# A change to a kernel

A Trainium2 kernel in Tile. Each change is traced through the code before it is run; then its result is given, and at the end why.

## The inputs

From the reference program:

~~~python
kernel_name = 'mk_macaron_d4_jaxref_r8_4f9ed2'
~~~

The reference program's inputs, by name, type and shape:

~~~text
L0_attn_x: float32 [4, 256, 256]
L0_attn_w_qkv: float32 [256, 768]
L0_attn_w_out: float32 [256, 256]
L0_attn_ln_scale: float32 [16]
L0_attn_ln_bias: float32 [16]
L0_ffn_lut: float32 [16]
L0_ffn_gate_idx: int32 [688, 256]
L0_ffn_up_idx: int32 [688, 256]
L0_ffn_down_idx: int32 [256, 688]
L1_attn_freqs: float32 [256, 32, 2]
L1_attn_wq_w: float32 [2048, 256]
L1_attn_wq_b: float32 [2048]
L1_attn_wkv_a_w: float32 [64, 256]
L1_attn_wkv_b_w: float32 [4096, 64]
L1_attn_norm_w: float32 [64]
L1_attn_out_w: float32 [256, 2048]
L1_attn_out_b: float32 [256]
L1_ffn_W_router: float32 [256, 8]
L1_ffn_We_gate: float32 [8, 256, 176]
L1_ffn_We_up: float32 [8, 256, 176]
L1_ffn_We_down: float32 [8, 176, 256]
L1_ffn_Ws_gate: float32 [256, 352]
L1_ffn_Ws_up: float32 [256, 352]
L1_ffn_Ws_down: float32 [352, 256]
L2_attn_Wq: float32 [256, 2048]
L2_attn_Wk: float32 [256, 2048]
L2_attn_Wv: float32 [256, 2048]
L2_attn_Wa: float32 [256, 16]
L2_attn_ba: float32 [16]
L2_attn_Wb: float32 [256, 16]
L2_attn_bb: float32 [16]
L2_attn_Wg: float32 [256, 2048]
L2_attn_Wo: float32 [2048, 256]
L2_attn_qcw: float32 [2048, 4]
L2_attn_qcb: float32 [2048]
L2_attn_kcw: float32 [2048, 4]
L2_attn_kcb: float32 [2048]
L2_attn_vcw: float32 [2048, 4]
L2_attn_vcb: float32 [2048]
L2_attn_ln_w: float32 [128]
L2_attn_ln_b: float32 [128]
L2_ffn_gate_w: float32 [64, 256]
L2_ffn_gate_up_proj: float32 [64, 256, 192]
L2_ffn_down_proj: float32 [64, 96, 256]
L2_ffn_shared_gate_w: float32 [192, 256]
L2_ffn_shared_up_w: float32 [192, 256]
L2_ffn_shared_down_w: float32 [256, 192]
L3_attn_wq: float32 [256, 256]
L3_attn_wk: float32 [256, 64]
L3_attn_wv: float32 [256, 64]
L3_attn_wo: float32 [256, 256]
L3_attn_wiq: float32 [256, 16]
L3_attn_wik: float32 [256, 16]
L3_attn_cwa: float32 [16]
L3_attn_cwb: float32 [16]
L3_ffn_w_up_q: int32 [1024, 256]
L3_ffn_w_up_scale: float32 [1024, 4]
L3_ffn_b_up: float32 [1024]
L3_ffn_w_up_lora_a: float32 [256, 16]
L3_ffn_w_up_lora_b: float32 [16, 1024]
L3_ffn_w_down_q: int32 [256, 1024]
L3_ffn_w_down_scale: float32 [256, 16]
L3_ffn_b_down: float32 [256]
L3_ffn_w_down_lora_a: float32 [1024, 16]
L3_ffn_w_down_lora_b: float32 [16, 256]
~~~

## The kernel

This version passes the check below. Parts that the changes do not touch are left out, as marked.

~~~python
from contextlib import ExitStack, contextmanager
from types import SimpleNamespace
import numpy as np
import concourse.bass as bass
import concourse.tile as tile
from concourse import mybir
F32 = mybir.dt.float32
I32 = mybir.dt.int32
U32 = mybir.dt.uint32
AF = mybir.ActivationFunctionType
ALU = mybir.AluOpType
AX = mybir.AxisListType
PSUM = bass.MemoryType.PSUM
DRAM = bass.MemoryType.DRAM
P = 128
B, S, D = 4, 256, 256
T = B * S
NT = T // P
KC = D // P
HALF = 512
SLOT = 4096
NEG = -1.0e30
def _constants():
    parts, at, n = [], {}, 0
    def put(name, a):
        nonlocal n
        a = np.ascontiguousarray(a, dtype=np.float32).reshape(P, -1)
        at[name] = (n, n + a.shape[1])
        parts.append(a)
        n += a.shape[1]
    p = np.arange(P)
    col = np.arange(P)
    put("ident", np.eye(P))
    put("before", (p[:, None] < col[None, :]))
    put("ones", np.ones((P, P)))
    put("iota", np.tile(np.arange(64.0), (P, 1)))
    put("trash", (64 * 64 + p)[:, None])
    tri = np.where(col[None, :] <= p[:, None], 0.0, NEG)
    put("causal", np.concatenate([tri, tri, np.zeros((P, P))], 1))
    pos = np.arange(S, dtype=np.float32).reshape(2, P).T
    inv = (1.0 / 10000.0 ** (np.arange(0, 16, 2, dtype=np.float32) / np.float32(16))).astype(np.float32)
    ang = (pos[:, :, None] * inv).astype(np.float32)
    c, s = np.cos(ang), np.sin(ang)
    put("cos_h", np.concatenate([c, c], 2))
    put("sin_h", np.concatenate([-s, s], 2))
    put("cos_p", np.stack([c, c], 3))
    put("sin_p", np.stack([-s, s], 3))
    blk = (np.arange(2)[None, :, None] * 8 + p[:, None, None] // 16) == np.arange(16)
# ... lines 49 to 61 stand in the diff
class Maker:
    def __init__(self, tc, io, ctx):
        self.tc, self.nc, self.io = tc, tc.nc, io
        nc = self.nc
        pool = lambda name, bufs, **kw: ctx.enter_context(tc.tile_pool(name=name, bufs=bufs, **kw))
        self.const = pool("const", 1)
        self.resid = pool("resid", 1)
        self.turn = 0
        self.ident = self.table(self.const, "ident")
        self.eps5 = self.const.tile([P, 1], F32, name="eps5")
# ... lines 72 to 77 left out
        self.xT = [self.resid.tile([P, KC, HALF], F32, name=f"xT{h}") for h in range(2)]
    def table(self, pool, name):
        a, b = CONST_AT[name]
        t = pool.tile([P, b - a], F32, name=f"t_{name}", bufs=1)
        self.nc.sync.dma_start(out=t, in_=self.io.consts[:, a:b])
        return t
    @contextmanager
    def banks(self, mm, tr, acc):
        assert mm + tr + acc <= 8
        with ExitStack() as ctx:
            pool = lambda name, bufs: ctx.enter_context(self.tc.tile_pool(name=name, bufs=bufs, space=PSUM))
            self.psum, self.pacc = pool("psum", mm), pool("pacc", acc)
            self.ptr = pool("ptr", tr) if tr else None
            yield
    def mm_bank(self):
        return self.psum.tile([P, 512], F32, name="mmb")
    def tr_bank(self):
        if self.ptr is None:
            return self.mm_bank()
        return self.ptr.tile([P, 512], F32, name="trb")
# ... lines 98 to 101 left out
        t = self.wts.tile([P, SLOT], F32, name="slot")
        return t[:, :n]
    def mm(self, out, pairs, **kw):
        last = len(pairs) - 1
        for i, (a, b) in enumerate(pairs):
            self.nc.tensor.matmul(out=out, lhsT=a, rhs=b, start=i == 0, stop=i == last, **kw)
    def tr(self, out, in_):
        n = in_.shape[0]
        self.nc.tensor.transpose(out, in_, self.ident[:n, :n])
    def copy(self, out, in_):
        self.turn ^= 1
        if self.turn:
            self.nc.vector.tensor_copy(out, in_)
        else:
            self.nc.scalar.copy(out, in_)
    def xk(self, k, t):
        return self.xT[t // 4][:, k, (t % 4) * P : (t % 4 + 1) * P]
    def row_bcast(self, pool, ap, n, name):
        t = pool.tile([P, n], F32, name=name)
        self.nc.sync.dma_start(out=t, in_=ap.partition_broadcast(P))
        return t
    def norm(self, keep=None):
        nc, tc = self.nc, self.tc
        with tc.tile_pool(name="norm", bufs=2) as wk:
            mv = wk.tile([P, NT, 2], F32, name="mv")
            for t in range(NT):
                st = wk.tile([P, 6], F32, name="st")
                nc.vector.bn_stats(st, self.x[t])
                nc.vector.bn_aggr(mv[:, t, :], st)
            sd = wk.tile([P, NT], F32, name="sd")
            nc.scalar.activation(sd, mv[:, :, 1], AF.Sqrt, bias=self.eps5)
            rs = wk.tile([P, NT], F32, name="rs")
            nc.vector.reciprocal(rs, sd)
            for t in range(NT):
                xn = keep[t] if keep is not None else wk.tile([P, D], F32, name="xn", bufs=3)
                nc.vector.tensor_scalar(xn, self.x[t], mv[:, t, 0:1], rs[:, t : t + 1], ALU.subtract, ALU.mult)
                tb = self.tr_bank()
                for k in range(KC):
                    self.tr(tb[:, k * P : (k + 1) * P], xn[:, k * P : (k + 1) * P])
                self.copy(
                    self.xT[t // 4][:, :, (t % 4) * P : (t % 4 + 1) * P],
                    tb[:, : KC * P].rearrange("p (k t) -> p k t", k=KC),
                )
    def gated(self, wk, half, wg, wu, sizes, name):
        nc = self.nc
        h = wk.tile([P, len(sizes), HALF], F32, name=name)
        for f, n in enumerate(sizes):
            g, u = self.mm_bank(), self.mm_bank()
            self.mm(g[:n], [(wg(k, f), self.xT[half][:, k, :]) for k in range(KC)])
            self.mm(u[:n], [(wu(k, f), self.xT[half][:, k, :]) for k in range(KC)])
            sg = wk.tile([P, HALF], F32, name="sg")
            nc.scalar.activation(sg[:n], g[:n], AF.Silu)
            nc.vector.tensor_tensor(h[:n, f, :], sg[:n], u[:n], ALU.mult)
# ... lines 155 to 174 stand in the diff
    s = m.slot(2 * 688 * 2)
    w.g = s[:, : 2 * 688].rearrange("p (k o) -> p k o", k=2)
    w.u = s[:, 2 * 688 :].rearrange("p (k o) -> p k o", k=2)
    s = m.slot(2 * 768 + 2 * 256 + 6 * 256)
    w.qkv = s[:, : 2 * 768].rearrange("p (k o) -> p k o", k=2)
    w.o = s[:, 2 * 768 : 2 * 1024].rearrange("p (k o) -> p k o", k=2)
    w.d = s[:, 2 * 1024 :].rearrange("p (f o) -> p f o", f=6)
    with m.tc.tile_pool(name="l0w", bufs=1) as wk:
        lut = m.row_bcast(wk, io.L0_ffn_lut, 16, "lut")
        idx = []
        for name in ("gate", "up"):
# ... lines 186 to 190 left out
            idx.append(t.rearrange("p c d -> p (c d)"))
        t = wk.tile([P, 2, 688], I32, name="idx_down")
        nc.sync.dma_start(out=t, in_=io.L0_ffn_down_idx.rearrange("(c p) d -> p c d", p=P))
        idx.append(t.rearrange("p c d -> p (c d)"))
        nc.sync.dma_start(out=w.qkv, in_=io.L0_attn_w_qkv.rearrange("(k p) o -> p k o", p=P))
        nc.sync.dma_start(out=w.o, in_=io.L0_attn_w_out.rearrange("(k p) o -> p k o", p=P))
        nat = []
        for n, t in enumerate(idx):
            width = t.shape[1]
            a = wk.tile([P, width], F32, name=f"nat{n}")
            for c in range(16):
# ... lines 202 to 204 left out
                e = wk.tile([P, 1536], F32, name="one", bufs=2)
                nc.vector.tensor_scalar(e[:, :width], t, float(c), lut[:, c : c + 1], ALU.is_equal, ALU.mult)
                nc.vector.tensor_tensor(a, a, e[:, :width], ALU.add)
            nat.append(a)
        for a, out in ((nat[0], w.g), (nat[1], w.u)):
            a = a.rearrange("p (c d) -> p c d", c=6)
            for k in range(KC):
                for c0, n in ((0, 4), (4, 2)):
                    tb = m.tr_bank()
                    for c in range(c0, c0 + n):
                        r = P if c < 5 else 48
                        m.tr(tb[:, (c - c0) * P : (c - c0) * P + r], a[:r, c, k * P : (k + 1) * P])
# ... lines 217 to 219 left out
        for f in range(6):
            r = P if f < 5 else 48
            tb = m.tr_bank()
            for c in range(2):
                m.tr(tb[:r, c * P : (c + 1) * P], a[:, c, f * P : f * P + r])
            m.copy(w.d[:r, f, :], tb[:r, :256])
    return w
def l0_ffn(m, w):
    m.norm()
    sizes = [P] * 5 + [48]
    with m.tc.tile_pool(name="l0f", bufs=2) as wk:
        for half in range(2):
# ... lines 232 to 242 left out
def l0_attn(m, w):
    nc, io = m.nc, m.io
    m.norm()
    with m.tc.tile_pool(name="l0a", bufs=2) as wk:
        sc = m.row_bcast(wk, io.L0_attn_ln_scale, 16, "sc")
        bi = m.row_bcast(wk, io.L0_attn_ln_bias, 16, "bi")
        cos, sin = (m.table(wk, n).rearrange("p (i d) -> p i d", i=2) for n in ("cos_h", "sin_h"))
        heads = lambda a: a.unsqueeze(1).to_broadcast([P, 32, 16])
        dims = lambda a: a.unsqueeze(2).to_broadcast([P, 32, 16])
        for b in range(B):
            qT = wk.tile([P, 4, S], F32, name="qT")
            kT = wk.tile([P, 4, S], F32, name="kT")
            v1 = [wk.tile([P, 16, 17], F32, name=f"v1_{i}") for i in range(2)]
            for i in range(2):
                t = 2 * b + i
                qk, v = m.mm_bank(), m.mm_bank()
                m.mm(qk, [(m.xk(k, t), w.qkv[:, k, :512]) for k in range(KC)])
                m.mm(v[:, :256], [(m.xk(k, t), w.qkv[:, k, 512:]) for k in range(KC)])
# ... lines 261 to 267 left out
                for a, z in ((0, 8), (8, 0)):
                    nc.vector.tensor_tensor(
                        sw[:, :, a : a + 8], raw[:, :, z : z + 8],
                        sin[:, i, a : a + 8].unsqueeze(1).to_broadcast([P, 32, 8]), ALU.mult,
                    )
                nc.vector.tensor_tensor(r, r, sw, ALU.add)
                mean = wk.tile([P, 32], F32, name="mean")
                nc.vector.tensor_reduce(mean, r, AX.X, ALU.add)
                nc.vector.tensor_scalar(mean, mean, 1.0 / 16, None, ALU.mult)
                nc.vector.tensor_tensor(r, r, dims(mean), ALU.subtract)
                sq = wk.tile([P, 32, 16], F32, name="sq")
                nc.scalar.activation(sq, r, AF.Square)
                var = wk.tile([P, 32], F32, name="var")
                nc.vector.tensor_reduce(var, sq, AX.X, ALU.add)
                sd = wk.tile([P, 32], F32, name="sd")
                nc.scalar.activation(sd, var, AF.Sqrt, bias=m.eps5, scale=1.0 / 16)
# ... lines 284 to 287 left out
                pad = wk.tile([P, 32, 32], F32, name="pad")
                nc.gpsimd.memset(pad[:, :, 16:], 0.0)
                nc.vector.tensor_tensor(pad[:, :, :16], r, heads(bi), ALU.add)
                pad = pad.rearrange("p h d -> p (h d)")
                for n, out in ((0, qT), (1, kT)):
                    tb = m.tr_bank()
                    for g in range(4):
                        m.tr(tb[:, g * P : (g + 1) * P], pad[:, (n * 4 + g) * P : (n * 4 + g + 1) * P])
                    m.copy(out[:, :, i * P : (i + 1) * P], tb.rearrange("p (g t) -> p g t", g=4))
            outs = [m.acc_bank() for _ in range(2)]
            for h in range(16):
                g, rows = h // 4, slice(32 * (h % 4), 32 * (h % 4) + 16)
                s = m.mm_bank()
                kh, qh = kT[rows, g, :], qT[rows, g, :]
# ... lines 302 to 331 left out
def router(m, wk, wr, experts, keep):
# ... lines 333 to 336 left out
    wide = lambda a: a.unsqueeze(2).to_broadcast([P, NT, experts])
# ... lines 338 to 351 left out
    at = wk.tile([P, NT, keep], F32, name="r_at")
# ... lines 353 to 355 left out
    nc, io = m.nc, m.io
# ... lines 357 to 373 left out
def l1_ffn(m, w):
    nc = m.nc
    m.norm()
    with m.tc.tile_pool(name="l1f", bufs=2) as wk:
        val, at = router(m, wk, w.r, 8, 2)
# ... lines 379 to 385 left out
        for half in range(2):
# ... lines 387 to 418 left out
def l1_attn_weights(m):
    nc, io = m.nc, m.io
# ... lines 421 to 430 left out
    with m.tc.tile_pool(name="l1w", bufs=2) as wk:
# ... lines 432 to 504 left out
def l1_attn(m, w):
    nc = m.nc
    m.norm()
    scale = float(np.float32(1.0) / np.sqrt(np.float32(128)))
    with m.tc.tile_pool(name="l1a", bufs=2) as wk:
# ... lines 510 to 513 left out
        for t in range(NT):
# ... lines 515 to 518 left out
            sq = wk.tile([P, 64], F32, name="sq")
# ... lines 520 to 522 left out
        nc.scalar.activation(sd, ss, AF.Sqrt, bias=m.eps6, scale=1.0 / 64)
# ... lines 524 to 530 left out
        for b in range(B):
            half, at = b // 2, (b % 2) * S
            v = [wk.tile([P, 2048], F32, name=f"v{i}") for i in range(2)]
            for i in range(2):
                t = 2 * b + i
                for c in range(4):
                    vp = m.mm_bank()
# ... lines 538 to 585 left out
def l2_ffn_weights(m):
    nc, io = m.nc, m.io
# ... lines 588 to 592 left out
    with m.tc.tile_pool(name="l2w", bufs=1) as wk:
# ... lines 594 to 615 left out
def l2_ffn(m, w):
    nc, io = m.nc, m.io
    E, K, CAP = 64, 6, 64
    with ExitStack() as ctx:
        pool = lambda name, bufs, **kw: ctx.enter_context(m.tc.tile_pool(name=name, bufs=bufs, **kw))
        one = pool("l2f1", 1)
# ... lines 622 to 626 left out
        m.norm(keep=xn)
        iota, trash = m.table(one, "iota"), m.table(one, "trash")
        place = one.tile([P, NT, E], F32, name="place")
        wt = one.tile([P, NT, K], F32, name="wt")
        rows = one.tile([P, NT * K], I32, name="rows")
        with m.tc.tile_pool(name="l2r", bufs=1) as wk:
            val, at = router(m, wk, w.r, E, K)
# ... lines 634 to 636 left out
            for k in range(K):
# ... lines 638 to 641 left out
                else:
                    nc.vector.tensor_tensor(sel, sel, eq, ALU.add)
                eqs.append(eq)
            before, ones = m.table(wk, "before"), m.table(wk, "ones")
# ... lines 646 to 648 left out
            for t in range(NT):
                m.mm(cnt[:, t * E : (t + 1) * E], [(before, sel[:, t, :]), (ones, run)])
                if t + 1 < NT:
                    nxt = wk.tile([P, E], F32, name="run", bufs=2)
                    nc.vector.tensor_tensor(nxt, run, sel[:, t, :], ALU.add)
                    run = nxt
            nc.vector.scalar_tensor_tensor(
                place, cnt.rearrange("p (t e) -> p t e", t=NT), 1.0, sel, ALU.add, ALU.mult
            )
            nc.vector.tensor_scalar(place, place, -1.0, None, ALU.add)
            pk = wk.tile([P, NT, K], F32, name="pk")
            for k in range(K):
                pr = wk.tile([P, NT, E], F32, name="pr", bufs=2)
                nc.vector.tensor_tensor(pr, eqs[k], place, ALU.mult)
                nc.vector.tensor_reduce(pk[:, :, k], pr, AX.X, ALU.add)
            kept = wk.tile([P, NT, K], F32, name="kept")
            nc.vector.tensor_scalar(kept, pk, float(CAP), None, ALU.is_lt)
            nc.vector.tensor_tensor(wt, val[:, :, :K], kept, ALU.mult)
            row = wk.tile([P, NT, K], F32, name="row")
            nc.vector.scalar_tensor_tensor(row, at, float(CAP), pk, ALU.mult, ALU.add)
            nc.vector.tensor_scalar(row, row, trash, None, ALU.subtract)
            nc.vector.tensor_tensor(row, row, kept, ALU.mult)
            nc.vector.tensor_scalar(row, row, trash, None, ALU.add)
            nc.vector.tensor_copy(rows, row.rearrange("p t k -> p (t k)"))
        wk = pool("l2f", 2)
        y = [one.tile([P, D], F32, name=f"y{t}") for t in range(NT)]
        for g in range(8):
# ... lines 676 to 685 left out
            acc = [m.acc_bank() for _ in range(KC)]
            for t in range(NT):
                hot = wk.tile([P, 8, CAP], F32, name="hot", bufs=3)
                nc.vector.tensor_tensor(
                    hot, place[:, t, 8 * g : 8 * g + 8].unsqueeze(2).to_broadcast([P, 8, CAP]),
                    iota.unsqueeze(1).to_broadcast([P, 8, CAP]), ALU.is_equal,
# ... lines 692 to 700 left out
            for q in range(2):
# ... lines 702 to 711 left out
                nc.scalar.activation(sg, hp[:, :, 0, :], AF.Silu)
# ... lines 713 to 724 left out
        for half in range(2):
            cols = lambda f: slice(f * 96, f * 96 + 96)
# ... lines 727 to 731 left out
        for t in range(NT):
            for k in range(K):
                got = wk.tile([P, D], F32, name="got", bufs=6)
                nc.gpsimd.indirect_dma_start(
                    out=got, out_offset=None, in_=eo,
                    in_offset=bass.IndirectOffsetOnAxis(ap=rows[:, t * K + k : t * K + k + 1], axis=0),
                )
                nc.vector.scalar_tensor_tensor(y[t], got, wt[:, t, k : k + 1], y[t], ALU.mult, ALU.add)
            m.add_to_x(t, y[t], 0.5)
def l2_attn_weights(m):
    nc, io = m.nc, m.io
    w = SimpleNamespace()
    w.ab = m.small.tile([P, KC, 32], F32, name="l2_ab")
    w.ba = m.small.tile([16, 1], F32, name="l2_ba")
# ... lines 746 to 749 left out
    nc.sync.dma_start(out=w.ba, in_=io.L2_attn_ba.unsqueeze(1))
    w.bb = m.row_bcast(m.small, io.L2_attn_bb, 16, "l2_bb")
    w.ln = m.small.tile([P, 2], F32, name="l2_ln")
    nc.sync.dma_start(out=w.ln[:, 0:1], in_=io.L2_attn_ln_w.unsqueeze(1))
    nc.sync.dma_start(out=w.ln[:, 1:2], in_=io.L2_attn_ln_b.unsqueeze(1))
    nc.vector.tensor_scalar(w.ln, w.ln, 0.5, None, ALU.mult)
    w.conv = m.small.tile([P, 3, 5, 16], F32, name="l2_conv")
    with m.tc.tile_pool(name="l2aw", bufs=1) as wk:
        tb = m.tr_bank()
        for i, n in enumerate("qkv"):
            taps = wk.tile([16, P, 4], F32, name=f"taps{i}")
            nc.sync.dma_start(out=taps, in_=getattr(io, f"L2_attn_{n}cw").rearrange("(h p) j -> h p j", h=16))
            bias = wk.tile([16, P], F32, name=f"bias{i}")
            nc.sync.dma_start(out=bias, in_=getattr(io, f"L2_attn_{n}cb").rearrange("(h p) -> h p", h=16))
            for j in range(5):
                at = (i * 5 + j) * 16
                m.tr(tb[:, at : at + 16], taps[:, :, j] if j < 4 else bias)
        m.copy(w.conv, tb[:, :240].rearrange("p (i j h) -> p i j h", i=3, j=5))
    return w
def l2_attn(m, w):
# ... lines 770 to 775 stand in the diff
        one = pool("l2a1", 1)
# ... lines 777 to 795 stand in the diff
                m.mm(ps[:16], [(w.ab[:, k, :16], m.xT[half][:, k, :]) for k in range(KC)])
                nc.scalar.activation(
                    aT[:, 2 * half : 2 * half + 2].rearrange("h b c t -> h (b c t)"), ps[:16], AF.Sigmoid, bias=w.ba
                )
            ps = m.mm_bank()
            for t in range(NT):
                m.mm(ps[:, t * 16 : t * 16 + 16], [(m.xk(k, t), w.ab[:, k, 16:]) for k in range(KC)])
            nc.vector.tensor_tensor(
                beta, ps[:, : NT * 16].rearrange("p (t h) -> p t h", t=NT),
                w.bb.unsqueeze(1).to_broadcast([P, NT, 16]), ALU.add,
# ... lines 806 to 808 left out
            rec = pre.tile([16, 2, 1024], F32, name="rec")
# ... lines 810 to 812 left out
            d0 = pre.tile([16, B, C], F32, name="d0")
            d1 = pre.tile([16, B, C], F32, name="d1")
            tot = pre.tile([16, B, C], F32, name="tot")
            nc.vector.tensor_copy(d0, aT[:, :, 1, :])
            nc.gpsimd.memset(d0[:, :, 0:1], 0.0)
            nc.gpsimd.memset(d1, 0.0)
            nc.vector.tensor_copy(d1[:, :, 0:1], aT[:, :, 1, 0:1])
            flat = lambda x: x.rearrange("h b t -> h (b t)")
            nc.vector.tensor_tensor_scan(flat(tot), flat(d0), flat(d1), 0.0, ALU.mult, ALU.add)
            second = lambda i: rec[:, :, 512 + 256 * i : 768 + 256 * i].rearrange("h x (b t) -> h x b t", b=2)
            by_half = tot.rearrange("h (x b) t -> h x b t", x=2)
            nc.gpsimd.memset(second(1)[:, :, :, 0:1], 1.0)
            for x in range(2):
                nc.vector.tensor_copy(second(0)[:, x], by_half[:, x])
# ... lines 827 to 922 stand in the diff
                    m.mm(xp[rows(q + 1), c, :], [(lt[rows(q), c, rows(q + 1)], inv[rows(q), 0, c, :])])
            x5 = wk.tile([P, G, 32], F32, name="x5")
            for q in (1, 3):
                nc.scalar.copy(x5[rows(q)], xp[rows(q)])
            for q in range(4):
# ... lines 928 to 933 stand in the diff
                m.mm(ip[rows(1), c, :], [(inv[rows(1), 1, c, :], x5[rows(1), c, :])])
                for q in (0, 2):
                    m.mm(ip[rows(q), c, :], [(x5[rows(q + 1), c, :], inv[rows(q + 1), 1, c, :])])
# ... lines 937 to 974 stand in the diff
                m.mm(ps[:, b], [(full[:, 2 * b, :], r0[:, b, :])])
            nc.scalar.copy(of_chunk(0), ps)
            yield
# ... lines 978 to 991 stand in the diff
                m.mm(ps[:, b], [(full[:, 2 * b + 1, :], r1[:, b, :])])
            nc.vector.tensor_copy(of_chunk(1), ps)
            yield
            op = m.acc_bank().rearrange("p (c d) -> p c d", c=G)
            for c in range(G):
                pairs = [(att[:, c, :], u[:, c, :])]
                if c % 2:
# ... lines 999 to 1008 stand in the diff
        def finish(half, g, wg, wo):
            while done.get((half, g), 0) < 4:
                yield
            o, sd = outs[half, g], sums[half, g]
            nc.scalar.activation(sd, sd, AF.Sqrt, bias=eps, scale=1.0 / P)
            nc.vector.reciprocal(sd, sd)
            for c in range(G):
                t = half * G + c
                z = wk.tile([P, 4, C], F32, name="z")
                nc.gpsimd.tensor_tensor(z, o[:, c], sd[:, c, :].unsqueeze(2).to_broadcast([P, 4, C]), ALU.mult)
                gp = m.mm_bank()
                for i in range(4):
                    m.mm(gp[:, i * C : (i + 1) * C], [(wg[:, k, i * C : (i + 1) * C], m.xk(k, t)) for k in range(KC)])
                th = wk.tile([P, 4 * C], F32, name="th")
                nc.scalar.activation(th, gp, AF.Tanh, scale=0.5)
                yield
                tb = m.tr_bank()
                for i in range(4):
                    m.tr(tb[:, i * C : (i + 1) * C], z[:, i, :])
                zT = wk.tile([P, 4 * C], F32, name="zT")
                nc.scalar.activation(zT, tb, AF.Identity, bias=w.ln[:, 1:2], scale=w.ln[:, 0:1])
                nc.vector.scalar_tensor_tensor(zT, th, 1.0, zT, ALU.add, ALU.mult)
                yield
                res = m.acc_bank()[:, :D]
# ... lines 1033 to 1055 stand in the diff
    s = m.slot(4096)
    w.up = s[:, :2048].rearrange("p (k f) -> p k f", k=KC)
    w.down = s[:, 2048:].rearrange("p (f d) -> p f d", f=8)
    w.ua = m.small.tile([P, KC, 16], F32, name="l3_ua")
    w.ub = m.small.tile([16, 1024], F32, name="l3_ub")
    w.da = m.small.tile([P, 8, 16], F32, name="l3_da")
    w.db = m.small.tile([17, D], F32, name="l3_db")
    w.bu = m.small.tile([P, 8], F32, name="l3_bu")
    nc.sync.dma_start(out=w.ua, in_=io.L3_ffn_w_up_lora_a.rearrange("(k p) r -> p k r", p=P))
    nc.sync.dma_start(out=w.ub, in_=io.L3_ffn_w_up_lora_b)
    nc.sync.dma_start(out=w.da, in_=io.L3_ffn_w_down_lora_a.rearrange("(f p) r -> p f r", p=P))
    nc.sync.dma_start(out=w.db[:16], in_=io.L3_ffn_w_down_lora_b)
    nc.sync.dma_start(out=w.db[16:17], in_=io.L3_ffn_b_down.unsqueeze(0))
    with m.tc.tile_pool(name="l3w", bufs=1) as wk:
        bu = wk.tile([8, P], F32, name="bu")
        nc.sync.dma_start(out=bu, in_=io.L3_ffn_b_up.rearrange("(f p) -> f p", p=P))
        tb = m.tr_bank()
        m.tr(tb[:, :8], bu)
        m.copy(w.bu, tb[:, :8])
        for name, rows, cols in (("up", 8, D), ("down", 2, 1024)):
            q = wk.tile([P, rows * cols // 64, 64], I32, name=f"q_{name}")
            sc = wk.tile([P, rows * cols // 64], F32, name=f"s_{name}")
            a = wk.tile([P, rows * cols // 64, 64], F32, name=f"w_{name}")
            nc.sync.dma_start(
                out=q.rearrange("p (c g) i -> p c (g i)", c=rows),
                in_=getattr(io, f"L3_ffn_w_{name}_q").rearrange("(c p) d -> p c d", p=P),
            )
            nc.sync.dma_start(
                out=sc.rearrange("p (c g) -> p c g", c=rows),
                in_=getattr(io, f"L3_ffn_w_{name}_scale").rearrange("(c p) g -> p c g", p=P),
            )
            nc.vector.scalar_tensor_tensor(
                a, q, -7.5, sc.unsqueeze(2).to_broadcast([P, rows * cols // 64, 64]), ALU.add, ALU.mult
            )
            a = a.rearrange("p (c g) i -> p c (g i)", c=rows)
            if name == "up":
                for k in range(KC):
                    for g in range(2):
                        tb = m.tr_bank()
                        for i in range(4):
                            m.tr(tb[:, i * P : (i + 1) * P], a[:, 4 * g + i, k * P : (k + 1) * P])
                        m.copy(w.up[:, k, g * 512 : (g + 1) * 512], tb)
            else:
                for g in range(4):
                    tb = m.tr_bank()
                    for i in range(4):
                        f, c = 2 * g + i // 2, i % 2
                        m.tr(tb[:, i * P : (i + 1) * P], a[:, c, f * P : (f + 1) * P])
                    m.copy(w.down[:, 2 * g : 2 * g + 2, :], tb.rearrange("p (f d) -> p f d", f=2))
    return w
def l3_ffn(m, w):
    nc = m.nc
    m.norm()
    with m.tc.tile_pool(name="l3f", bufs=2) as wk:
        for half in range(2):
            xh = m.xT[half]
            ps = m.mm_bank()
            m.mm(ps[:16], [(w.ua[:, k, :], xh[:, k, :]) for k in range(KC)])
            low = wk.tile([16, HALF], F32, name="low")
            m.copy(low, ps[:16])
            h = wk.tile([P, 8, HALF], F32, name="h")
            for f in range(8):
                fs = slice(f * P, (f + 1) * P)
                ps = m.mm_bank()
                m.mm(ps, [(w.up[:, k, fs], xh[:, k, :]) for k in range(KC)] + [(w.ub[:, fs], low)])
                nc.scalar.activation(h[:, f, :], ps, AF.Relu, bias=w.bu[:, f : f + 1])
# ... lines 1122 to 1126 left out
            for q in range(4):
                qs = slice(q * P, (q + 1) * P)
# ... lines 1129 to 1131 left out
def l3_attn_weights(m):
    nc, io = m.nc, m.io
    w = SimpleNamespace()
    s = m.slot(768 + 512)
    w.qkv = s[:, :768].rearrange("p (k f) -> p k f", k=KC)
    w.o = s[:, 768:].rearrange("p (k f) -> p k f", k=KC)
    for name, a, b in (("wq", 0, 256), ("wk", 256, 320), ("wv", 320, 384)):
        nc.sync.dma_start(out=w.qkv[:, :, a:b], in_=getattr(io, f"L3_attn_{name}").rearrange("(k p) f -> p k f", p=P))
    nc.sync.dma_start(out=w.o, in_=io.L3_attn_wo.rearrange("(k p) f -> p k f", p=P))
    w.c = m.small.tile([64, 2], F32, name="l3_c")
    for i, n in enumerate("ab"):
        for h in range(4):
            nc.sync.dma_start(out=w.c[16 * h : 16 * h + 16, i : i + 1], in_=getattr(io, f"L3_attn_cw{n}").unsqueeze(1))
    return w
def softmax(m, wk, e, src, scale, name):
    nc = m.nc
    p, g, n = src.shape
    wide = lambda a: a.unsqueeze(2).to_broadcast([p, g, n])
    st = wk.tile([p, g], F32, name=name + "_m")
    nc.vector.tensor_reduce(st, src, AX.X, ALU.max)
    nc.vector.tensor_tensor(e, src, wide(st), ALU.subtract)
    nc.scalar.activation(e, e, AF.Exp, scale=scale)
    sm = wk.tile([p, g], F32, name=name + "_s")
    nc.vector.tensor_reduce(sm, e, AX.X, ALU.add)
    nc.vector.reciprocal(sm, sm)
    nc.vector.tensor_tensor(e, e, wide(sm), ALU.mult)
def l3_attn(m, w):
    nc = m.nc
    m.norm()
    with m.tc.tile_pool(name="l3a1", bufs=1) as one, m.tc.tile_pool(name="l3a", bufs=2) as wk:
        cos, sin = (m.table(one, n).rearrange("p (i d r) -> p i d r", i=2, r=2) for n in ("cos_p", "sin_p"))
        block = m.table(one, "block").rearrange("p (i h s) -> p i h s", i=2, h=8)
        diag = m.table(one, "diag").rearrange("p (h s) -> p h s", h=8)
        cw = one.tile([64, 2, 4], F32, name="cw")
        for i in range(2):
            nc.vector.tensor_scalar(cw[:, i, :], diag[:64, :4, 0], w.c[:, i : i + 1], None, ALU.mult)
        both = one.tile([8, 4], F32, name="both")
        nc.vector.tensor_tensor(both, m.ident[:8, :4], m.ident[:8, 4:8], ALU.add)
        nc.vector.tensor_scalar(both, both, 0.5, None, ALU.mult)
        for b in range(B):
            qT = wk.tile([P, 2, S], F32, name="qT")
            kT = wk.tile([64, S], F32, name="kT")
            rot, raws = [], []
            for i in range(2):
                t = 2 * b + i
                ps = m.mm_bank()
                m.mm(ps[:, :384], [(m.xk(k, t), w.qkv[:, k, :]) for k in range(KC)])
# ... lines 1179 to 1182 left out
                for a in range(2):
                    wide = lambda x: x[:, i, :, a].unsqueeze(1).to_broadcast([P, 20, 8])
# ... lines 1185 to 1204 left out
            wt = wk.tile([P, 2, 4], F32, name="wt")
# ... lines 1206 to 1239 left out
            for i in range(2):
# ... lines 1241 to 1246 left out
                att = wk.tile([P, 16, 16], F32, name="att")
# ... lines 1248 to 1262 left out
def program(tc, io):
    with ExitStack() as ctx:
        m = Maker(tc, io, ctx)
        nc = m.nc
        slots = lambda: tc.tile_pool(name="wts", bufs=6)
        with tc.tile_pool(name="small2", bufs=1) as small2:
            with m.banks(4, 2, 2), slots() as m.wts:
# ... lines 1270 to 1273 left out
                with tc.tile_pool(name="small1", bufs=1) as m.small:
# ... lines 1275 to 1283 left out
            with m.banks(4, 2, 2), slots() as m.wts:
                l2_ffn(m, w)
                with tc.tile_pool(name="small3", bufs=1) as m.small:
# ... lines 1287 to 1296 left out
    io, arrays = SimpleNamespace(), {}
# ... lines 1298 to 1308 left out
    io.consts = give("consts", CONSTS)
    out = nc.dram_tensor("out_0_dram", (B, S, D), F32, kind="ExternalOutput").ap()
    io.out = out.rearrange("b s d -> (b s) d")
# ... lines 1312 to 1319 left out
~~~

## The check

Each version is built for the chip and then run in the instruction-level simulator with its race detector on. The run must end, and the outputs must be finite and agree with the reference within bounds. A version can fail by a data race, a semaphore race, a deadlock, NaN or inf, wrong values, a read of memory that it has not written, or a refusal by the build. The simulator fills memory that was never written with NaN and refuses most reads of bytes that still belong to an earlier tile. Tile gives a tile its slot at its first write; tiles of one tag take their slots in the order in which the code first writes them, while other ready work may be reordered; a deadlock over slots is found when the kernel is built.

## Change 1, to the kernel above

~~~diff
--- before.py
+++ after.py
@@ -49,13 +49,8 @@
     put("block", np.repeat(blk[:, :, None, :], 8, 2))
     put("diag", np.repeat(((p[:, None] // 16) == np.arange(8))[:, :, None], 16, 2))
     put("centre", np.eye(P) - 1.0 / P)
-    put("ident32", np.tile(np.eye(32), (4, 1)))
-    merge = np.zeros((P, 5, 2, 16))
-    for k in range(5):
-        w = 1 << k
-        mate = (p[:, None] % 32 // (2 * w)) == np.arange(16)[None, :] // w
-        odd = ((p // w) % 2 == 1)[:, None]
-        merge[:, k, 0], merge[:, k, 1] = mate & odd, mate & ~odd
+    odd = (p // 16 % 2 == 1)[:, None, None]
+    merge = np.broadcast_to(np.concatenate([odd, ~odd], 1), (P, 2, 16))
     put("merge", merge)
     return np.concatenate(parts, 1), at
 CONSTS, CONST_AT = _constants()
@@ -155,20 +150,23 @@
         return h
     def add_to_x(self, t, got, scale):
         self.nc.vector.scalar_tensor_tensor(self.x[t], got, scale, self.x[t], ALU.mult, ALU.add)
-def staggered(parts, width, apart):
-    parts, live, turn = iter(parts), [], apart
-    more = True
+def turns(parts, width, apart):
+    parts, live, turn, more = iter(parts), [], 0, True
     while more or live:
         if more and len(live) < width and (not live or turn >= apart):
-            part = next(parts, None)
-            more = part is not None
+            new = next(parts, None)
+            more = new is not None
             if more:
-                live.append(part)
+                live.append(new)
                 turn = 0
         turn += 1
         for g in list(live):
             if next(g, live) is live:
                 live.remove(g)
+        yield
+def staggered(parts, width, apart):
+    for _ in turns(parts, width, apart):
+        pass
 def l0_weights(m):
     nc, io = m.nc, m.io
     w = SimpleNamespace()
@@ -770,6 +768,7 @@
     nc, io = m.nc, m.io
     m.norm()
     C, G = P, 4
+    AHEAD = 10
     ident = m.ident
     with ExitStack() as ctx:
         pool = lambda name, bufs, **kw: ctx.enter_context(m.tc.tile_pool(name=name, bufs=bufs, **kw))
@@ -777,19 +776,18 @@
         centre = m.table(one, "centre")
         eps = one.tile([P, 1], F32, name="eps")
         nc.gpsimd.memset(eps, 1e-5 / P)
-        small = m.table(one, "ident32")
-        keep = one.tile([P, 5, 2, G, 16], mybir.dt.uint8, name="keep")
-        spare = [one.tile([P, G, 32], F32, name=f"spare{i}") for i in range(4)]
-        whole = [one.tile([P, G, C], F32, name=f"whole{i}") for i in range(4)]
+        keep = one.tile([P, 2, 32, 16], mybir.dt.uint8, name="keep")
+        tri = [one.tile([P, 1056], F32, name=f"tri{i}") for i in range(2)]
+        whole = [one.tile([P, G, C], F32, name=f"whole{i}") for i in range(3)]
         upper = [one.tile([64, G, 64], F32, name=f"upper{i}") for i in range(2)]
-        for t in spare + whole + upper:
+        for t in tri + whole + upper:
             nc.gpsimd.memset(t, 0.0)
         scr = pool("l2ad", 1, space=DRAM).tile([16, 2, 1024], F32, name="scr")
         beta = one.tile([P, NT, 16], F32, name="beta")
         with m.tc.tile_pool(name="l2a0", bufs=1) as pre:
-            merge = m.table(pre, "merge").rearrange("p (n i j) -> p n i j", n=5, i=2)
-            for c in range(G):
-                nc.gpsimd.tensor_copy(keep[:, :, :, c, :], merge)
+            merge = m.table(pre, "merge").rearrange("p (o j) -> p o j", o=2)
+            nc.gpsimd.tensor_copy(keep, merge.unsqueeze(2).to_broadcast([P, 2, 32, 16]))
+            nc.gpsimd.memset(tri[1].rearrange("p (a b) -> p a b", b=33)[:, :, 0:1], 1.0)
             aT = pre.tile([16, B, 2, C], F32, name="aT")
             for half in range(2):
                 ps = m.mm_bank()
@@ -827,96 +825,109 @@
                 nc.vector.tensor_copy(second(1)[:, x, :, 1:], by_half[:, x, :, : C - 1])
             nc.sync.dma_start(out=scr, in_=rec)
         wk = pool("l2a", 2)
-        def weights(h):
+        rows = lambda q, n=32: slice(q * n, q * n + n)
+        def block(a, n, odd):
+            return a.rearrange("p c (j z i) -> p (c j) z i", z=2, i=n)[:, :, odd, :]
+        def weights(h, which):
             ws = []
-            for n in "qkv":
+            for n in which:
                 t = wk.tile([P, KC, C], F32, name=f"w{n}")
                 nc.sync.dma_start(
                     out=t, in_=getattr(io, f"L2_attn_W{n}")[:, h * C : (h + 1) * C].rearrange("(k p) f -> p k f", p=P)
                 )
                 ws.append(t)
             return ws
-        done = {}
-        outs, sums, turn = {}, {}, [0]
-        def head(h, half, ws):
-            g, unit = h // 4, 2 * h + half
-            xh = m.xT[half]
-            bc = wk.tile([P, 1024], F32, name="bc", bufs=3)
-            nc.sync.dma_start(out=bc, in_=scr[h, half, :].partition_broadcast(P))
-            dg = wk.tile([P, G, C], F32, name="dg")
+        def project(y, i, h, half, wt):
+            ps = m.mm_bank()
+            m.mm(ps, [(wt[:, k, :], m.xT[half][:, k, :]) for k in range(KC)])
+            tap = lambda j: w.conv[:, i, j, h : h + 1]
+            nc.scalar.activation(y, ps, AF.Identity, bias=tap(4), scale=tap(3))
+            ps, yi = (a.rearrange("p (b t) -> p b t", b=2) for a in (ps, y))
+            for j in (2, 1, 0):
+                d = 3 - j
+                nc.vector.scalar_tensor_tensor(
+                    yi[:, :, d:], ps[:, :, : S - d], tap(j), yi[:, :, d:], ALU.mult, ALU.add
+                )
+            nc.scalar.activation(y, y, AF.Silu)
+        done, outs, sums, keys, groups = {}, {}, {}, {}, {}
+        def key(h, half, wt):
+            g, at = h // 4, (half * 4 + h % 4) * G
+            bc = wk.tile([P, 512], F32, name="bca")
+            nc.sync.dma_start(out=bc, in_=scr[h, half, :512].partition_broadcast(P))
+            dg = wk.tile([P, G, C], F32, name="dg", bufs=1)
             nc.gpsimd.tensor_tensor(
                 dg, ident.unsqueeze(1).to_broadcast([P, G, C]),
                 beta[:, half * G : half * G + G, h].unsqueeze(2).to_broadcast([P, G, C]), ALU.mult,
             )
-            inv = wk.tile([P, 2, G, 32], F32, name="inv", bufs=4)
-            nc.gpsimd.tensor_copy(inv.rearrange("p o c t -> p (o c) t"), small.unsqueeze(1).to_broadcast([P, 2 * G, 32]))
-            dec = wk.tile([P, 1 + G * C], F32, name="dec", bufs=3)
+            dec = wk.tile([P, 1 + G * C], F32, name="dec", bufs=AHEAD)
             nc.gpsimd.memset(dec[:, 0:1], 0.0)
-            nc.vector.tensor_tensor_scan(
-                dec[:, 1:], bc[:, :512], dg.rearrange("p c t -> p (c t)"), 0.0, ALU.mult, ALU.add
-            )
-            y = wk.tile([P, 3, 2 * S], F32, name="y", bufs=4)
-            for i in (1, 0, 2):
-                ps = m.mm_bank()
-                m.mm(ps, [(ws[i][:, k, :], xh[:, k, :]) for k in range(KC)])
-                ps = ps.rearrange("p (b t) -> p b t", b=2)
-                pad = wk.tile([P, 2, S + 3], F32, name="pad", bufs=3)
-                nc.gpsimd.memset(pad[:, :, :3], 0.0)
-                tap = lambda j: w.conv[:, i, j, h : h + 1]
-                yi = y[:, i, :].rearrange("p (b t) -> p b t", b=2)
-                nc.scalar.copy(pad[:, :, 3:], ps)
-                nc.scalar.activation(yi, ps, AF.Identity, bias=tap(4), scale=tap(3))
-                for j in range(3):
-                    nc.vector.scalar_tensor_tensor(yi, pad[:, :, j : j + S], tap(j), yi, ALU.mult, ALU.add)
-                nc.scalar.activation(y[:, i, :], y[:, i, :], AF.Silu)
-                yield
-            col = lambda i, c: y[:, i, c * C : (c + 1) * C]
-            kk, kq = (m.mm_bank().rearrange("p (c t) -> p c t", c=G) for _ in range(2))
-            for i, ps in ((1, kk), (0, kq)):
-                for c in range(G):
-                    m.mm(ps[:, c], [(col(1, c), col(i, c))])
-            lt = wk.tile([P, G, C], F32, name="lt", bufs=3)
+            nc.vector.tensor_tensor_scan(dec[:, 1:], bc, dg.rearrange("p c t -> p (c t)"), 0.0, ALU.mult, ALU.add)
+            kT = wk.tile([P, G * C], F32, name="kT", bufs=AHEAD)
+            project(kT, 1, h, half, wt)
+            yield
+            kk = m.mm_bank().rearrange("p (c t) -> p c t", c=G)
+            for c in range(G):
+                m.mm(kk[:, c], [(kT[:, c * C : (c + 1) * C], kT[:, c * C : (c + 1) * C])])
+            lt = wk.tile([P, G, C], F32, name="lt", bufs=AHEAD)
             nc.vector.scalar_tensor_tensor(
                 lt, kk, -1.0, dec[:, : G * C].rearrange("p (c t) -> p c t", c=G), ALU.mult, ALU.mult
             )
-            att = wk.tile([P, G, C], F32, name="att", bufs=4)
-            nc.vector.tensor_tensor(att, kq, dec[:, 1:].rearrange("p (c t) -> p c t", c=G), ALU.mult)
-            yield
-            rows = lambda q, n=32: slice(q * n, q * n + n)
-            lc = wk.tile([P, 2, G, 32], F32, name="lc", bufs=3)
+            keys[h, half] = dec, kT, lt
+            if g not in groups:
+                groups[g] = SimpleNamespace(n=0, lc=wk.tile([P, 32, 32], F32, name="lc"))
             for q in range(4):
-                nc.gpsimd.tensor_copy(lc[rows(q), 1], lt[rows(q), :, rows(q)])
-            nc.vector.transpose(*(lc[:, o].rearrange("p c i -> p (c i)") for o in range(2)))
-            def block(a, n, odd):
-                return a.rearrange("p c (j z i) -> p (c j) z i", z=2, i=n)[:, :, odd, :]
-            def merge(o, n, level, data):
-                nc.vector.copy_predicated(
-                    block(inv[:, o], n, o), keep[:, level, o].rearrange("p c (j i) -> p (c j) i", i=n), data
-                )
-            merge(1, 1, 0, block(lc[:, 1], 1, 1))
-            merge(0, 1, 0, block(lc[:, 0], 1, 0))
-            every = [(c, rows(q)) for c in range(G) for q in range(4)]
-            for level in range(1, 5):
+                nc.gpsimd.tensor_copy(groups[g].lc[rows(q), at : at + G, :], lt[rows(q), :, rows(q)])
+            groups[g].n += 1
+            yield
+        def solve(g):
+            while g not in groups or groups[g].n < 8:
                 yield
-                n = 1 << level
-                part = lambda a, c, r, odd: block(a[r, c : c + 1], n, odd)
-                wide = lambda a: a.rearrange("p c (j i) -> p c j i", i=n)
-                xp = m.mm_bank()[:, :64].rearrange("p (c z) -> p c z", c=G)
-                for c, r in every:
-                    m.mm(wide(xp[r, c : c + 1])[:, 0], [(lc[r, 1, c, :], part(inv[:, 0], c, r, 0))])
-                turn[0] += 1
-                xs = spare[turn[0] % 4]
-                nc.scalar.copy(block(xs, n, 0), xp.rearrange("p c (j i) -> p (c j) i", i=n))
-                yield
-                ip = m.mm_bank()[:, :128].rearrange("p (o c z) -> p o c z", o=2, c=G)
-                for c, r in every:
-                    m.mm(wide(ip[r, 1, c : c + 1])[:, 0], [(xs[r, c, :], part(inv[:, 1], c, r, 1))])
-                for c, r in every:
-                    m.mm(wide(ip[r, 0, c : c + 1])[:, 0], [(inv[r, 1, c, :], part(xs, c, r, 0))])
-                for o in (1, 0):
-                    merge(o, n, level, ip[:, o].rearrange("p c (j i) -> p (c j) i", i=n))
-            yield
-            full, low = whole[unit % 4], upper[unit % 2]
+            r = groups[g]
+            low, out = tri
+            nc.vector.transpose(low[:, :1024], r.lc.rearrange("p n t -> p t n"))
+            pairs = lambda a: a.rearrange("p (z r) -> p z r", z=2)[:, :, :512].rearrange("p z (t s) -> p z t s", s=32)
+            l_, o_ = pairs(low), pairs(out)
+            yield
+            for t in range(1, 16):
+                pr = wk.tile([P, 2, t, t], F32, name="pr", bufs=1)
+                nc.vector.tensor_tensor(
+                    pr, l_[:, :, t, :t].unsqueeze(2).to_broadcast([P, 2, t, t]),
+                    o_[:, :, :t, :t].rearrange("p z k s -> p z s k"), ALU.mult,
+                )
+                nc.vector.tensor_reduce(o_[:, :, t, :t], pr, AX.X, ALU.add)
+                if t % 3 == 0:
+                    yield
+            r.inv = inv = wk.tile([P, 2, 32, 32], F32, name="inv")
+            sq = out[:, :1024].rearrange("p (t s) -> p t s", s=32)
+            nc.vector.transpose(inv[:, 1].rearrange("p n t -> p t n"), sq)
+            nc.vector.transpose(inv[:, 0].rearrange("p n s -> p s n"), sq.rearrange("p t s -> p s t"))
+            yield
+            n = 16
+            every = [(c, rows(q)) for c in range(32) for q in range(4)]
+            xp = m.mm_bank().rearrange("p (c z) -> p c z", z=n)
+            for c, q in every:
+                m.mm(xp[q, c], [(r.lc[q, c, :], inv[q, 0, c, :n])])
+            xs = low[:, :1024].rearrange("p (c z) -> p c z", z=32)
+            nc.scalar.copy(xs[:, :, :n], xp)
+            yield
+            ip = [m.mm_bank().rearrange("p (c z) -> p c z", z=n) for o in range(2)]
+            for c, q in every:
+                m.mm(ip[1][q, c], [(xs[q, c, :], inv[q, 1, c, n:])])
+            for c, q in every:
+                m.mm(ip[0][q, c], [(inv[q, 1, c, :], xs[q, c, :n])])
+            for o in range(2):
+                at = slice(o * n, o * n + n)
+                nc.vector.copy_predicated(inv[:, o, :, at], keep[:, o], ip[o])
+            yield
+            r.ready = True
+        def head(h, half, wq, wv):
+            g, unit = h // 4, 4 * half + h % 4
+            dec, kT, lt = keys.pop((h, half))
+            inv = groups[g].inv[:, :, unit * G : unit * G + G, :]
+            bc = wk.tile([P, 512], F32, name="bcb")
+            nc.sync.dma_start(out=bc, in_=scr[h, half, 512:].partition_broadcast(P))
+            turn = (2 * h + half)
+            full, low = whole[turn % 3], upper[turn % 2]
             xp = m.mm_bank()[:, :128].rearrange("p (c i) -> p c i", c=G)
             for c in range(G):
                 for q in (0, 2):
@@ -928,6 +939,8 @@
                 nc.gpsimd.tensor_copy(full[rows(q), :, rows(q)], inv[rows(q), 1])
             for q in range(2):
                 nc.gpsimd.tensor_copy(low[rows(q), :, rows(q)], inv[rows(q), 0])
+            qT = wk.tile([P, G * C], F32, name="qT")
+            project(qT, 0, h, half, wq)
             yield
             ip = m.mm_bank()[:, :128].rearrange("p (c i) -> p c i", c=G)
             for c in range(G):
@@ -937,38 +950,45 @@
             nc.scalar.copy(low[rows(1), :, rows(0)], ip[rows(1)])
             for q in (0, 2):
                 nc.vector.tensor_copy(full[rows(q), :, rows(q + 1)], ip[rows(q)])
+            vT = wk.tile([P, G * C], F32, name="vT")
+            project(vT, 2, h, half, wv)
             yield
             top, bottom = rows(0, 64), rows(1, 64)
             xp = m.mm_bank()[:, :256].rearrange("p (c i) -> p c i", c=G)
             for c in range(G):
                 m.mm(xp[bottom, c, :], [(lt[top, c, bottom], low[:, c, :])])
-            x6 = wk.tile([P, G, 64], F32, name="x6")
+            x6 = wk.tile([P, G, 64], F32, name="x6", bufs=1)
             nc.scalar.copy(x6[bottom], xp[bottom])
+            kq = m.mm_bank().rearrange("p (c t) -> p c t", c=G)
+            for c in range(G):
+                m.mm(kq[:, c], [(kT[:, c * C : (c + 1) * C], qT[:, c * C : (c + 1) * C])])
+            att = wk.tile([P, G, C], F32, name="att")
+            nc.vector.tensor_tensor(att, kq, dec[:, 1:].rearrange("p (c t) -> p c t", c=G), ALU.mult)
             yield
             ip = m.mm_bank()[:, :256].rearrange("p (c i) -> p c i", c=G)
             for c in range(G):
                 m.mm(ip[top, c, :], [(x6[bottom, c, :], full[bottom, c, bottom])])
             nc.vector.tensor_copy(full[top, :, bottom], ip[top])
-            yield
             two = lambda a: a[:, :256].rearrange("p (b t) -> p b t", b=2)
-            vp, kp = two(m.mm_bank()), two(m.tr_bank())
+            vp, kp = two(m.mm_bank()), two(m.mm_bank())
             for b in range(2):
-                m.mm(vp[:, b], [(col(2, 2 * b), centre)])
-                m.tr(kp[:, b], col(1, 2 * b))
-            r0 = wk.tile([P, 2, C], F32, name="r0")
+                at = slice(2 * b * C, 2 * b * C + C)
+                m.mm(vp[:, b], [(vT[:, at], centre)])
+                m.tr(kp[:, b], kT[:, at])
+            r0 = wk.tile([P, 2, C], F32, name="r0", bufs=1)
             nc.scalar.copy(r0, vp)
-            kd = wk.tile([P, 2, C], F32, name="kd")
+            kd = wk.tile([P, 2, C], F32, name="kd", bufs=1)
             last = dec[:, 1:].rearrange("p (b z) -> p b z", b=2)[:, :, C - 1 : C]
             nc.vector.tensor_tensor(kd, kp, last.to_broadcast([P, 2, C]), ALU.mult)
-            ka = wk.tile([P, 2, C], F32, name="ka")
-            of = lambda i: y[:, i, :].rearrange("p (b z t) -> p b z t", b=2, z=2)[:, :, 1, :]
+            ka = wk.tile([P, 2, C], F32, name="ka", bufs=1)
+            of = lambda a: a.rearrange("p (b z t) -> p b z t", b=2, z=2)[:, :, 1, :]
             nc.vector.scalar_tensor_tensor(
-                ka, of(1), -1.0, bc[:, 768:].rearrange("p (b t) -> p b t", b=2), ALU.mult, ALU.mult
+                ka, of(kT), -1.0, bc[:, 256:].rearrange("p (b t) -> p b t", b=2), ALU.mult, ALU.mult
             )
-            qa = wk.tile([P, 2, C], F32, name="qa")
-            nc.gpsimd.tensor_tensor(qa, of(0), bc[:, 512:768].rearrange("p (b t) -> p b t", b=2), ALU.mult)
-            yield
-            u = wk.tile([P, G, C], F32, name="u", bufs=3)
+            qa = wk.tile([P, 2, C], F32, name="qa", bufs=1)
+            nc.gpsimd.tensor_tensor(qa, of(qT), bc[:, :256].rearrange("p (b t) -> p b t", b=2), ALU.mult)
+            yield
+            u = wk.tile([P, G, C], F32, name="u")
             of_chunk = lambda z: u.rearrange("p (b z) t -> p b z t", b=2)[:, :, z, :]
             ps = two(m.mm_bank())
             for b in range(2):
@@ -978,14 +998,15 @@
             ps = two(m.mm_bank())
             for b in range(2):
                 m.mm(ps[:, b], [(kd[:, b, :], u[:, 2 * b, :])])
-            st = wk.tile([P, 2, C], F32, name="st")
+            st = wk.tile([P, 2, C], F32, name="st", bufs=1)
             nc.scalar.copy(st, ps)
             yield
             ps = two(m.mm_bank())
             for b in range(2):
-                m.mm(ps[:, b], [(col(2, 2 * b + 1), centre), (ka[:, b, :], st[:, b, :])])
-            r1 = wk.tile([P, 2, C], F32, name="r1")
-            nc.vector.tensor_copy(r1, ps)
+                at = slice((2 * b + 1) * C, (2 * b + 2) * C)
+                m.mm(ps[:, b], [(vT[:, at], centre), (ka[:, b, :], st[:, b, :])])
+            r1 = wk.tile([P, 2, C], F32, name="r1", bufs=1)
+            nc.scalar.copy(r1, ps)
             yield
             ps = two(m.mm_bank())
             for b in range(2):
@@ -999,10 +1020,10 @@
                     pairs.append((qa[:, c // 2, :], st[:, c // 2, :]))
                 m.mm(op[:, c], pairs)
             if (half, g) not in outs:
-                outs[half, g] = wk.tile([P, G, 4, C], F32, name="o", bufs=4)
+                outs[half, g] = wk.tile([P, G, 4, C], F32, name="o")
                 sums[half, g] = wk.tile([P, G, 4], F32, name="ss", bufs=4)
             nc.scalar.copy(outs[half, g][:, :, h % 4, :], op)
-            sq = wk.tile([P, G, C], F32, name="sq")
+            sq = wk.tile([P, G, C], F32, name="sq", bufs=1)
             nc.scalar.activation(sq, op, AF.Square)
             nc.vector.tensor_reduce(sums[half, g][:, :, h % 4], sq, AX.X, ALU.add)
             done[half, g] = done.get((half, g), 0) + 1
@@ -1033,23 +1054,41 @@
                 m.mm(res, [(zT[:, i * C : (i + 1) * C], wo[:, i, :]) for i in range(4)])
                 m.add_to_x(t, res, 1.0)
                 yield
-        def parts():
-            for g in range(4):
+        def ends(g):
+            wg = wk.tile([P, KC, 512], F32, name="wg", bufs=1)
+            nc.sync.dma_start(
+                out=wg, in_=io.L2_attn_Wg[:, g * 512 : (g + 1) * 512].rearrange("(k p) f -> p k f", p=P)
+            )
+            wo = wk.tile([P, 4, D], F32, name="wo", bufs=1)
+            nc.sync.dma_start(
+                out=wo, in_=io.L2_attn_Wo[g * 512 : (g + 1) * 512, :].rearrange("(h p) d -> p h d", p=P)
+            )
+            return wg, wo
+        def all_keys(g):
+            for half in range(2):
                 for h in range(4 * g, 4 * g + 4):
-                    ws = weights(h)
-                    for half in range(2):
-                        yield head(h, half, ws)
-                wg = wk.tile([P, KC, 512], F32, name="wg")
-                nc.sync.dma_start(
-                    out=wg, in_=io.L2_attn_Wg[:, g * 512 : (g + 1) * 512].rearrange("(k p) f -> p k f", p=P)
-                )
-                wo = wk.tile([P, 4, D], F32, name="wo")
-                nc.sync.dma_start(
-                    out=wo, in_=io.L2_attn_Wo[g * 512 : (g + 1) * 512, :].rearrange("(h p) d -> p h d", p=P)
-                )
+                    yield from key(h, half, *weights(h, "k"))
+        def all_heads(g):
+            while not hasattr(groups.get(g), "ready"):
+                yield
+            ws = ends(g)
+            def parts():
                 for half in range(2):
-                    yield finish(half, g, wg, wo)
-        staggered(parts(), 4, 6)
+                    for h in range(4 * g, 4 * g + 4):
+                        yield head(h, half, *weights(h, "qv"))
+                    yield finish(half, g, *ws)
+            yield from turns(parts(), 3, 4)
+        def ahead(g):
+            yield from all_keys(g)
+            yield from solve(g)
+        for _ in ahead(0):
+            pass
+        for g in range(4):
+            live = [all_heads(g)] + ([ahead(g + 1)] if g < 3 else [])
+            while live:
+                for a in list(live):
+                    if next(a, live) is live:
+                        live.remove(a)
 def l3_ffn_weights(m):
     nc, io = m.nc, m.io
     w = SimpleNamespace()
~~~

### Trace

1. The hunks in order.
 - `_constants`: "ident32" goes, and "merge" becomes [P, 2, 16].
 - `turns`: a generator that yields once per pass; `staggered` now drains it.
 - `l2_attn` head: `AHEAD = 10`.
 - Pool `one`: `keep` [P,2,32,16] uint8, `tri` (two of 1056 columns), `whole` cut to three; `spare` goes.
 - Pre block: `keep` filled by one copy, and column 0 of each 33 in `tri[1]` set to 1.
 - `project`, `key`: tags `bca`, `dg` (1), `dec`, `kT`, `lt` (10 each), `lc`, and banks of tag `mmb`.
 - `solve`: `pr` (1), `inv` (2), three banks.
 - `head`: takes `dec, kT, lt` from `keys`, `inv` from its group; tags `qT`, `vT`, `bcb`; several tags cut to one buffer.
 - Tail: `ends`, `all_keys`, `all_heads`, `ahead`, and a loop that alternates heads of g with keys of g+1.

2. Constants and masks. `odd` has shape [P,1,1]; the concatenation on axis 1 gives [P,2,1] and the broadcast [P,2,16]. `put` reshapes this to 32 columns, and `"p (o j) -> p o j", o=2` reads 32 columns. The copy into `keep` repeats it over 32 blocks. `o=0` marks odd 16-row halves and writes columns 0–15; `o=1` marks even halves and writes columns 16–31. Both are the off-diagonal blocks of the two orientations. This closes.

3. `tri`. Are parts of `tri[1]` read unwritten? `for t in tri + whole + upper:` memsets all 1056 columns. The step of 33 puts the ones at t*32+t for t = 0..31, plus a harmless one in the spare tail. The view `pairs` splits 1056 into two runs of 528 and takes 512 from each; run 1 starts at 528 = 16*32+16, so it is the lower right 16×16 block with row pitch 32. For row t = 1, `pr` is [P,2,1,1]; for t = 15 it is [P,2,15,15], 1800 bytes. Each row reads only earlier rows of `o_`, so the forward substitution is ordered. Its reads and writes follow in code order on one tracked tile.

4. Does `tri[1]` survive from group to group? Row t overwrites [:t], and diagonal and upper entries stay as set. `low` is fully rewritten in columns :1024 by the transpose; `xs` reuses those columns after the last read of `l_`. Columns 16–31 of `xs` are not read by the products shown, which use `:n` or full rows as output rows: `xs[q, c, :]` as lhsT does take all 32 columns. Those stale columns give output rows 16–31 of `ip[1]`, which `keep[:, 1]` masks out, being even halves only. Finite leftovers close it.

5. `project`. The first activation writes all of `y`; taps j = 2, 1, 0 shift by d = 1, 2, 3 within each sequence of S, which equals the old three-column zero pad. It reads one PSUM tensor and one SBUF tensor, so the rule in the Trainium skill's PSUM page of at most one PSUM tensor input holds.

6. Slots of `dec`, `kT`, `lt`. `for _ in ahead(0): pass` takes eight of ten slots for group 0. In the loop for g = 0 each round advances `all_heads(0)` once, then `ahead(1)` once. `key` has two yields: after `project(kT, 1, h, half, wt)` and after `groups[g].n += 1`. When a key returns, `yield from` moves to the next key inside the same step, so key k (0..7) has its first part in round 2k and its second in round 2k+1.

7. Heads. `turns(parts(), 3, 4)` starts head 0 in round 0. `turn` is reset, then incremented in that same pass, so it reads 4 at the start of round 4: head 1 starts there, head 2 in round 8 (two live then), head 3 in round 12. Segments of `head`, one per round:
 - segment 1 ends after `project(qT, 0, h, half, wq)`;
 - segment 2 after `project(vT, 2, h, half, wv)`;
 - segment 3 holds `xp` with `lt`, then `kq` with `kT`, then `att` with `dec`;
 - segment 4 holds `m.tr(kp[:, b], kT[:, at])`, `kd` with `last` of `dec`, and `ka` with `of(kT)`.
 So the last uses of `dec` and `kT` fall in segment 4, and of `lt` in segment 3. Head 0 lets go in round 3, head 1 in round 7, head 2 in round 11.

8. Can every key get a slot? Keys 0 and 1 of group 1 take slots nine and ten. Key 2 (rounds 4, 5) takes head 0's, free after round 3. Key 3 (rounds 6, 7) needs head 1's. Its first part holds a bank `ps` while `kT` waits; round 7 runs head 1's segment 4 before key 3's second part, so head 1's banks come before key 3's `kk` in code. That passes if enough banks rotate.

9. Key 4 (rounds 8, 9) needs a third release, that of head 2. Its second part, in round 9, does `kk = m.mm_bank()` followed by `m.mm(kk[:, c], [(kT[...], kT[...])])`. The first write of `kk` therefore needs key 4's `kT`, whose writing activation needs a slot. No slot is left until head 2's reads of its `kT` are done: `kq` in round 10, `kp` and `ka` in round 11.

10. Could head 2 go ahead of `kk` by reordering? `kq = m.mm_bank()` is of tag `mmb`, as is `kk`, and appears one round later. Tiles of one tag are first written in code order, so `kq` may not be written before `kk`. The cycle is: `kk` of key 4 waits for `kT` of key 4; that waits for head 2's `kT` slot; its release waits for `kq` of head 2; `kq` waits its turn behind `kk`. More banks do not open it, since the order binds and not the count. No other `kT` can be released instead: heads 0 and 1 have already served keys 2 and 3, head 3 starts in round 12, and keys 0–3 of group 1 are held for the next group's heads.

11. Is there a guard on how far keys run? `all_keys` has no test of free slots or finished heads; `AHEAD` appears only as `bufs=AHEAD`. Keys advance one per two rounds, heads one per four, so the lead grows past two spare slots by round 9.

12. Remaining places. `inv` and `lc` have two buffers for groups g and g+1, which fits. `o` has two for two halves. The bank count and surrounding pools of `l2_attn` stand in lines left out, so an exact space total cannot be formed.

13. Forecast: numerics and masks close, but the slots of `kT` and the order of tag `mmb` form a cycle at key 4 of group 1. It follows from trace order alone and holds on every schedule, so the build should find a deadlock before anything runs. A space refusal stays a smaller possibility.

Verdict before the run: it deadlocks (chance of passing: 6 in 100).

### Result

The version deadlocked.

~~~text
DeadlockException: Deadlock detected!
Tile wg_11064 (needed by I-11065, InstDMACopy from kernel.py::1059) is waiting for a slot of tag 'wg' (without tag= or offset=, a tile's tag is its name) of pool 'l2a' (bufs=1); all of that tag's slots are held by wg_9172.
Tile wo_11066 (needed by I-11067, InstDMACopy from kernel.py::1063) is waiting for a slot of tag 'wo' (without tag= or offset=, a tile's tag is its name) of pool 'l2a' (bufs=1); all of that tag's slots are held by wo_9174.
Tile ka_9667 (needed by I-9668, InstTensorScalarPtr from kernel.py::985) is waiting for a slot of tag 'ka' (without tag= or offset=, a tile's tag is its name) of pool 'l2a' (bufs=1); all of that tag's slots are held by ka_9483.
Tile dec_9555 (needed by I-9556, InstMemset from kernel.py::863) is waiting for a slot of tag 'dec' (without tag= or offset=, a tile's tag is its name) of pool 'l2a' (bufs=10); all of that tag's slots are held by dec_8565, dec_8594, dec_8623, dec_8652, dec_8681, dec_8710, dec_9215, dec_9284, dec_9371, dec_9451.
Tile dg_9633 (needed by I-9634, InstTensorTensor from kernel.py::858) is waiting for a slot of tag 'dg' (without tag= or offset=, a tile's tag is its name) of pool 'l2a' (bufs=1); all of that tag's slots are held by dg_9553.
Tile bca_9733 (needed by I-9734, InstDMACopy from kernel.py::856) is waiting for a slot of tag 'bca' (without tag= or offset=, a tile's tag is its name) of pool 'l2a' (bufs=2); all of that tag's slots are held by bca_9551, bca_9631.
Tile bcb_9954 (needed by I-9955, InstDMACopy from kernel.py::928) is waiting for a slot of tag 'bcb' (without tag= or offset=, a tile's tag is its name) of pool 'l2a' (bufs=2); all of that tag's slots are held by bcb_9520, bcb_9702.
Tile wq_10220 (needed by I-10221, InstDMACopy from kernel.py::835) is waiting for a slot of tag 'wq' (without tag= or offset=, a tile's tag is its name) of pool 'l2a' (bufs=2); all of that tag's slots are held by wq_9682, wq_9924.
[cut]
~~~

## Trying a fix

Steps 9 to 11 found this. `dec_9555` is key 4 of group 1; its ten holders are the six group 0 tiles `dec_8565` to `dec_8710` and four of group 1. `kk` behind it blocks the `mmb` order, so `ka_9667` waits on `ka_9483`. `all_keys` lacks a guard.

~~~diff
--- before.py
+++ after.py
@@ -851,4 +851,5 @@
             nc.scalar.activation(y, y, AF.Silu)
         done, outs, sums, keys, groups = {}, {}, {}, {}, {}
+        free = [AHEAD]
         def key(h, half, wt):
             g, at = h // 4, (half * 4 + h % 4) * G
@@ -986,7 +987,8 @@
                 ka, of(kT), -1.0, bc[:, 256:].rearrange("p (b t) -> p b t", b=2), ALU.mult, ALU.mult
             )
+            free[0] += 1
+            yield
             qa = wk.tile([P, 2, C], F32, name="qa", bufs=1)
             nc.gpsimd.tensor_tensor(qa, of(qT), bc[:, :256].rearrange("p (b t) -> p b t", b=2), ALU.mult)
-            yield
             u = wk.tile([P, G, C], F32, name="u")
             of_chunk = lambda z: u.rearrange("p (b z) t -> p b z t", b=2)[:, :, z, :]
@@ -1068,4 +1070,7 @@
             for half in range(2):
                 for h in range(4 * g, 4 * g + 4):
+                    while not free[0]:
+                        yield
+                    free[0] -= 1
                     yield from key(h, half, *weights(h, "k"))
         def all_heads(g):
~~~

A key now starts only after code has been written for the last uses of a `dec`, `kT` and `lt` it can replace, so `kk` never waits for a later bank. Group 0 takes eight of ten and heads run regardless, so the guard ends. Moving `qa` one segment later puts its next write after the previous head's `op`, again within one buffer. No space is added; the unseen bank count, a space total or hidden numerics remain the risks. Chance of passing: 82 in 100.

The patched version passed the check.

The run confirms that the build finds no deadlock and the values hold; the patched version was not run on a chip. The patch cures the fault for the check: the guard counts traced releases. It gives up some of the keys' lead over the heads, and `qa` is computed one segment later. That move had no run of its own, so nothing proves it was needed. The printed code shows no other place to mend.

## Why change 1 failed

Tiles of one tag are first written in code order, a rule of the check. So when the first write of a producer's tile of a shared tag, here `kk`, waits for a slot of another tag, the reads that free that slot must not need, directly or through what they wait on, a tile of the shared tag that comes later in the code. Key 3 keeps to this: its first part comes before head 1's last reads, but its `kk` comes after them. Before the change each `head` made its own `dec`, `y` and `lt` and read them in the same generator, and `staggered(parts(), 4, 6)` spaced the heads, so no separate producer could outrun them.

On a chip. The build stops while the instructions are being ordered, so no program exists and nothing reaches a chip.

The trace in hindsight. The trace's verdict was right. Steps 9 and 10 decided it, and they hold.

Step 3 is false in "plus a harmless one in the spare tail": 1056 / 33 gives 32 positions, the last at 31 * 33 = 1023, so none lies in the tail. Step 4 is false in "are not read by the products shown": `xs[q, c, :]` reads columns 16–31, as the same step then says; the mask still discards the result.

The trace follows `kT`, while the visible message names `dec`; both have ten slots and the same releasing segment. The first result left the new numerics of steps 2 to 5 unsettled. The patched version changes no tile's size or buffer count and no arithmetic, so its run shows that the space and the numerics hold.

To carry over. When one generator produces tiles ahead for another that consumes them, count per turn the slots taken against those whose last read is already traced, and check whether the reads still to come need, directly or through what they wait on, a tag shared with the producer, and whether the producer's tile of that tag waits for the slot and comes first in the code. A buffer count alone does not limit how far the producer's code runs ahead.
